# A change to a kernel

A Trainium2 kernel in Tile. Each change is traced through the code before it is run; then its result is given, and at the end why.

## The inputs

From the reference program:

~~~python
kernel_name = 'mk_seq_postln_d1_jaxref_r4_4c2e28'
~~~

The reference program's inputs, by name, type and shape:

~~~text
L0_attn_X: float32 [4, 2048, 256]
L0_attn_Wq: float32 [256, 256]
L0_attn_bq: float32 [256]
L0_attn_Wk: float32 [256, 256]
L0_attn_bk: float32 [256]
L0_attn_Wv: float32 [256, 256]
L0_attn_bv: float32 [256]
L0_ffn_router_w: float32 [256, 16]
L0_ffn_router_bias: float32 [16]
L0_ffn_expert_gate_w: float32 [15, 256, 128]
L0_ffn_expert_up_w: float32 [15, 256, 128]
L0_ffn_expert_down_w: float32 [15, 128, 256]
L0_ffn_conv_w: float32 [128, 256, 3]
L0_ffn_shared_up_w: float32 [256, 128]
L0_ffn_shared_down_w: float32 [128, 256]
~~~

## The kernel

This version passes the check below. Parts that the changes do not touch are left out, as marked.

~~~python
from contextlib import ExitStack
import concourse.bass as bass
import concourse.tile as tile
from concourse import mybir
from concourse.bass import ds
from concourse.masks import make_identity
from concourse._compat import with_exitstack
F32 = mybir.dt.float32
I32 = mybir.dt.int32
U32 = mybir.dt.uint32
AF = mybir.ActivationFunctionType
ALU = mybir.AluOpType
# ... lines 13 to 15 left out
P = 128
B, L, D = 4, 2048, 256
# ... lines 18 to 22 left out
E, NI = 16, 128
TB = 512
# ... lines 25 to 33 left out
    ident = pool.tile([P, P], F32, tag="ident", name="ident")
# ... lines 35 to 44 left out
        nc.vector.tensor_scalar(f, f, float(mul), None, op0=ALU.mult)
# ... lines 46 to 61 left out
    eps = pool.tile([P, 1], F32, tag="eps", name="eps")
# ... lines 63 to 71 left out
    def at_row(name, pairs, other=0.0):
# ... lines 73 to 89 left out
    turn = pool.tile([P, P], F32, tag="turn", name="turn")
    for a in range(2):
        half = slice(64 * a, 64 * a + 64)
# ... lines 93 to 111 left out
    c.update(ident=ident, j64=j64, base=base, modd=modd, meven=meven, iota=iota, eps=eps)
# ... lines 113 to 115 left out
    ident = c["ident"]
    with ExitStack() as st:
        wp = st.enter_context(tc.tile_pool(name="a_w", bufs=1))
        p2 = st.enter_context(tc.tile_pool(name="a_2", bufs=3))
# ... lines 120 to 138 left out
        for ch in range(NCHUNK):
# ... lines 140 to 143 left out
            xT = p2.tile([P, 2, TB], F32, tag="xT", name=f"xT{ch}")
# ... lines 145 to 179 left out
    ident, iota = c["ident"], c["iota"]
# ... lines 181 to 183 left out
        p2 = st.enter_context(tc.tile_pool(name="b_2", bufs=2))
# ... lines 185 to 192 left out
        for half in range(2):
# ... lines 194 to 225 left out
        norm = p1.tile([P, 32, NB], F32, tag="norm", name="norm")
        nc.vector.tensor_tensor(norm, low, bcast(rm, NB), op=ALU.subtract)
        lowe = p1.tile([P, 32, NB], F32, tag="lowe", name="lowe")
        nc.scalar.activation(lowe, norm, AF.Exp)
        nc.vector.tensor_tensor(norm, norm, rep(band, 32), op=ALU.add)
# ... lines 231 to 246 left out
        at = p1.tile([P, NSEL], U32, tag="at", name="at")
# ... lines 248 to 252 left out
        pos = p1.tile([P, NSEL], F32, tag="pos", name="pos")
# ... lines 254 to 288 left out
        nc.vector.tensor_copy(keep["rows"], codeT[:, 0:2, :, :])
# ... lines 290 to 310 left out
        nc.vector.tensor_tensor(norm, norm, bcast(thr2, NB), op=ALU.is_lt)
# ... lines 312 to 358 left out
        pg = st.enter_context(tc.tile_pool(name="c_g", bufs=3))
        p1 = st.enter_context(tc.tile_pool(name="c_1", bufs=1))
        p2 = st.enter_context(tc.tile_pool(name="c_2", bufs=2))
# ... lines 362 to 422 left out
            s["tiles"].append((sb, vt))
# ... lines 424 to 434 left out
            mt = p2.tile([P, 8, 33], F32, tag="mt", name=f"mt{g}")
# ... lines 436 to 440 left out
            sb, vt = s["tiles"][tp]
# ... lines 442 to 557 left out
        last = None
        for g in range(17):
            s = {"tiles": []}
# ... lines 561 to 585 left out
def prepare(tc, c, kf, x, weights, dram, nd, keep):
    nc = tc.nc
    ident = c["ident"]
    pe, dve, act, pool, sp = (
        InOrder(tc, e) for e in (nc.tensor, nc.vector, nc.scalar, nc.gpsimd, nc.sync)
    )
    with ExitStack() as st:
        wp = st.enter_context(tc.tile_pool(name="a_w", bufs=1))
        p1 = st.enter_context(tc.tile_pool(name="b_1", bufs=1))
        p2 = st.enter_context(tc.tile_pool(name="a_2", bufs=2))
        p4 = st.enter_context(tc.tile_pool(name="a_4", bufs=4))
# ... lines 597 to 599 left out
        pst = st.enter_context(tc.tile_pool(name="b_ps", bufs=1, space=PSUM))
# ... lines 601 to 607 left out
        for ch in range(3):
# ... lines 609 to 633 left out
        xT = wp.tile([P, 2, NT], F32, tag="xT", name="xT")
        xsum = wp.tile([P, 2, B * NB], F32, tag="xsum", name="xsum")
        def turn(ch):
            tok = slice(ch * TB, (ch + 1) * TB)
            xt = xts.pop(ch)
            for kc in range(2):
                pt = ps_t.tile([P, TB], F32, tag="pt", name=f"pt{ch}_{kc}")
                for j in range(4):
                    pe.transpose(
                        pt[:, j * P : (j + 1) * P], xt[:, j, kc * P : (kc + 1) * P], ident
                    )
                act.copy(xT[:, kc, tok], pt)
            dve.tensor_reduce(
                xsum[:, :, ch * 16 : ch * 16 + 16],
                xT[:, :, tok].rearrange("p k (n q) -> p k n q", q=BLK),
                axis=AX.X,
                op=ALU.add,
            )
# ... lines 652 to 694 left out
        for half in range(2):
# ... lines 696 to 710 left out
        norm = p1.tile([P, 32, NB], F32, tag="norm", name="norm")
# ... lines 712 to 825 left out
            at = p1.tile([P, R8], U32, tag="at", name="at")
# ... lines 827 to 832 left out
            pos = p1.tile([P, 2, R8], F32, tag="pos", name="pos")
# ... lines 834 to 950 left out
            dve.tensor_copy(keep["rows"][:, 0:2], coded[:, 0:2])
# ... lines 952 to 999 left out
        for ch in range(NCHUNK):
# ... lines 1001 to 1033 left out
def attend(tc, c, dram, keep, att, fills):
    nc = tc.nc
    ident = c["ident"]
    pe, dve, act, pool, sp = (
        InOrder(tc, e) for e in (nc.tensor, nc.vector, nc.scalar, nc.gpsimd, nc.sync)
    )
    def matmul(*args, **kw):
        return pe.matmul(*args, start=True, stop=True, **kw)
    rows_of = [dram[n].rearrange("n (h d) q -> (n h) (d q)", d=HD) for n in ("tabq", "tabk", "tabv")]
    NU = L // 256
    NX = L // P + 1
    NX0 = NX // 2 + 1
    GALL = 4 * B
    with ExitStack() as st:
        p1 = st.enter_context(tc.tile_pool(name="c_1", bufs=1))
        p2 = st.enter_context(tc.tile_pool(name="c_2", bufs=2))
        p3 = st.enter_context(tc.tile_pool(name="c_3", bufs=3))
        dp = st.enter_context(tc.tile_pool(name="c_d", bufs=1, space=DRAM))
        ps4 = st.enter_context(tc.tile_pool(name="c_p4", bufs=1, space=PSUM))
        ps2 = st.enter_context(tc.tile_pool(name="c_p2", bufs=1, space=PSUM))
        ps1 = st.enter_context(tc.tile_pool(name="c_p1", bufs=1, space=PSUM))
        NQ = 3
        KW = L + P
# ... lines 1057 to 1081 left out
        NO = 2
# ... lines 1083 to 1138 left out
            pa = ps4.tile([P, 4, 512], F32, tag="pa", name=f"pm{g}_{u}")
# ... lines 1140 to 1160 left out
            mt = p2.tile([32, P], F32, tag="mt", name=f"mt{g}_{h}")
# ... lines 1162 to 1169 left out
            pa = ps4.tile([P, 4, 512], F32, tag="pa", name=f"ps{g}_{u}")
# ... lines 1171 to 1219 left out
        tiles = {}
# ... lines 1221 to 1266 left out
                d["pa"] = ps2.tile([P, 2, 8, 2, 32], F32, tag="px", name=f"pS{k}")
# ... lines 1268 to 1446 left out
        def store_low(n):
            lv = keep["lw"].rearrange("p (c o b) x -> p b c o x", c=4, o=2)
# ... lines 1449 to 1455 stand in the diff
        def load_low(g, cc):
            b, i = g // 4, g % 4
            if cc == 0:
                groups[g]["lt"] = p1.tile([P, 16, 4, 18], F32, tag="lt", name=f"lt{g}")
            sp.dma_start(
# ... lines 1461 to 1519 left out
        TURN = 2 * NU
        plan = [[] for _ in range(TURN * (GALL + 3))]
        def put(slot, f, *args):
            plan[slot].append((f, args))
        OWN = {
            0: (0, 3, (6, 9, 10, 13)),
            1: (4, 7, (11, 14, 15, 18)),
# ... lines 1527 to 1560 stand in the diff
                put(z + scan, off_scan, g - 1)
                put(z + scan + 1, off_weights, g - 1)
                put(z + scale, off_scale, g - 1)
                put(z + at[0] - 2, off_hot, g - 1, 0)
                put(z + at[0] - 1, off_hot, g - 1, 1)
                for part in range(4):
# ... lines 1567 to 1586 stand in the diff
        for n in range(8):
            load(0, n)
        for k in range(NO):
# ... lines 1590 to 1602 left out
        for u in range(TURN // 2 * (GALL + 2)):
# ... lines 1604 to 1613 left out
            for f, args in plan[2 * u]:
                f(*args)
            if 0 <= us < NU * GALL:
                scores(us // NU, us % NU)
            if 0 <= uv < NU * GALL:
# ... lines 1619 to 1645 stand in the diff
    rw, rb, gw, uw, dw, cw, su, sd = w
    pe, dve, act, pool, sp = (
        InOrder(tc, e) for e in (nc.tensor, nc.vector, nc.scalar, nc.gpsimd, nc.sync)
    )
    with ExitStack() as st:
        wp = st.enter_context(tc.tile_pool(name="d_w", bufs=1))
        p1 = st.enter_context(tc.tile_pool(name="d_1", bufs=1))
        dp = st.enter_context(tc.tile_pool(name="d_d", bufs=1, space=DRAM))
        p2 = st.enter_context(tc.tile_pool(name="d_2", bufs=2))
# ... lines 1655 to 1661 stand in the diff
        ys = [dp.tile([TRASH[i], D], F32, tag=f"ys{i}", name=f"ys{i}") for i in range(NSEG)]
        accd = dp.tile([NT, D], F32, tag="accd", name="accd")
        dn = {}
        def load(ch):
            tok = ds(ch * TB, TB)
            d = dn[ch] = {}
            d["x"] = p3.tile([P, 4, D], F32, tag="xt", name=f"dx{ch}")
            sp.dma_start(out=d["x"], in_=x[tok, :].rearrange("(j p) f -> p j f", p=P))
            d["a"] = p3.tile([P, 4, D], F32, tag="at", name=f"da{ch}")
            sp.dma_start(out=d["a"], in_=att[tok, :].rearrange("(j p) f -> p j f", p=P))
        load(0)
        rwt = wp.tile([P, 2, E], F32, tag="rwt", name="rwt")
# ... lines 1674 to 1687 stand in the diff
        pool.affine_select(
            out=before, in_=before, pattern=[[1, P]], compare_op=ALU.is_gt, fill=0.0,
            base=0, channel_multiplier=-1,
        )
        trash = wp.tile([P, 2, max(SEGT)], F32, tag="trash", name="trash")
        pool.iota(
            trash, pattern=[[P, 2], [2 * P, max(SEGT)]], base=0, channel_multiplier=1,
            allow_small_or_imprecise_dtypes=True,
        )
        guw = wp.tile([P, NE, 2, 2 * NI], F32, tag="guw", name="guw")
        dwt = wp.tile([P, NE, D], F32, tag="dwt", name="dwt")
# ... lines 1699 to 1712 left out
            pm = ps_m.tile([P, TB], F32, tag="pm", name=f"pmc{k}")
# ... lines 1714 to 1720 left out
        segs = []
        seg_of = [i for i, n in enumerate(SEGS) for _ in range(n)]
        def begin(i):
            n = SEGT[i]
            def part(pl, tag, dt, k, *dims):
                size = k
                most = k * max(SEGT)
                for q in dims:
                    size, most = size * q, most * q
# ... lines 1730 to 1743 stand in the diff
            return segs[i], 4 * (ch - CH0[i])
# ... lines 1745 to 1790 stand in the diff
            pm = ps_m.tile([P, TB], F32, tag="pm", name=f"pmr{ch}")
            for j in range(4):
                o = pm[:, j * E : j * E + E]
                for k in range(2):
                    pe.matmul(
# ... lines 1796 to 1803 stand in the diff
            dve.tensor_reduce(sc[:, 0, :], pr, axis=AX.X, op=ALU.max)
            dve.tensor_tensor(pr, pr, bcast(sc[:, 0, :], E), op=ALU.subtract)
            act.activation(pr, pr, AF.Exp)
            d["pr"], d["sc"] = pr, sc
        def gate(ch):
# ... lines 1809 to 1828 stand in the diff
            pr, sc = d["pr"], d["sc"]
            dve.tensor_reduce(sc[:, 1, :], pr, axis=AX.X, op=ALU.add)
            dve.reciprocal(sc[:, 1, :], sc[:, 1, :])
            dve.tensor_tensor(pr, pr, bcast(sc[:, 1, :], E), op=ALU.mult)
            m8 = p2.tile([P, 4, 8], F32, tag="m8", name=f"m8_{ch}")
            i8 = p2.tile([P, 4, 8], U32, tag="i8", name=f"i8_{ch}")
            for j in range(4):
# ... lines 1836 to 1842 stand in the diff
            m8, i8, sc = d["m8"], d["i8"], d["sc"]
            f2 = p2.tile([P, 4, 2], F32, tag="f2", name=f"f2_{ch}")
            dve.tensor_copy(f2, i8[:, :, 0:2])
            dve.tensor_tensor(sc[:, 2, :], m8[:, :, 0], m8[:, :, 1], op=ALU.add)
            dve.tensor_scalar(sc[:, 2, :], sc[:, 2, :], 1e-6, None, op0=ALU.add)
            dve.reciprocal(sc[:, 2, :], sc[:, 2, :])
            for i in range(2):
                o = s["hot"][:, i, :, j0 : j0 + 4]
                dve.tensor_tensor(
                    o, bcast(iota[:, 0:E], 4), rep(f2[:, :, i], E), op=ALU.is_equal
                )
                wt = s["w"][:, i, j0 : j0 + 4]
# ... lines 1855 to 1900 stand in the diff
            sm = p1.tile([P, 6, E], F32, tag="plsm", name=f"plsm{i}")
            si = p1.tile([P, E], I32, tag="plsi", name=f"plsi{i}")
            end, start, tiles, tend, adj = (sm[:, q, :] for q in range(5))
# ... lines 1904 to 1911 left out
            dve.tensor_tensor(adj, tend, tiles, op=ALU.subtract)
            dve.scalar_tensor_tensor(
                adj, adj, float(P), start, op0=ALU.mult, op1=ALU.subtract
            )
# ... lines 1916 to 1925 stand in the diff
                dve.tensor_reduce(
                    pf, hot.rearrange("p e t -> p t e"), axis=AX.X, op=ALU.add
                )
                dve.tensor_copy(s["pos"][:, k, :], pf)
# ... lines 1930 to 1938 left out
            dve.tensor_scalar(tf, tf, float(NE - 1), None, op0=ALU.min)
            dve.tensor_copy(s["of"][:, 0:mt], tf)
        def scatter(i, t):
# ... lines 1942 to 1950 stand in the diff
                tc.declare_no_dep(
                    d.ins, group=f"scatter{i}", reason="no two choices have the same row"
                )
# ... lines 1954 to 1965 stand in the diff
                    d.ins, sent.name,
                    mybir.DependencyInfo(
                        mybir.DependencyClass.Sync, mybir.DependencyReason.DATA
# ... lines 1969 to 2040 stand in the diff
                    out=y, out_offset=None, in_=ys[seg_of[ch]],
                    in_offset=bass.IndirectOffsetOnAxis(
                        ap=s["back"][:, k, j0 + j : j0 + j + 1], axis=0
# ... lines 2044 to 2046 left out
        def final_sum(ch, j):
            s, j0 = place_of(ch)
            acc, got = fn[ch]["acc"], fn[ch]["got"]
            for k in range(2):
                dve.scalar_tensor_tensor(
                    acc[:, j, :], got[2 * j + k], s["w"][:, k, j0 + j : j0 + j + 1],
# ... lines 2053 to 2127 stand in the diff
    nc = tc.nc
    xf = x.flatten_outer_dims()
    of = out.flatten_outer_dims()
    cpool = ctx.enter_context(tc.tile_pool(name="const", bufs=1))
    dpool = ctx.enter_context(tc.tile_pool(name="dram", bufs=1, space=DRAM))
# ... lines 2133 to 2140 stand in the diff
    dram = {
        "qT": dpool.tile([D, NT], F32, tag="qT", name="qT"),
        "kT": dpool.tile([D, NT], F32, tag="kT", name="kT"),
        "tabq": dpool.tile([B * NB, D, BLK], F32, tag="tabq", name="tabq"),
        "tabk": dpool.tile([B * NB, D, BLK], F32, tag="tabk", name="tabk"),
        "tabv": dpool.tile([B * NB, D, BLK], F32, tag="tabv", name="tabv"),
        "v": dpool.tile([NT, H * 17], F32, tag="v", name="v"),
        "low": dpool.tile([B, 4, 4, NB // 4, 4, 18], F32, tag="low", name="low"),
        "list": dpool.tile([4, 16, NOFF], F32, tag="list", name="list"),
    }
    with tc.tile_pool(name="keepf", bufs=1) as kf:
        keep = {
            "rows": kf.tile([P, 3, OT, B], I32, tag="rows", name="rows"),
# ... lines 2154 to 2160 left out
        def fill(rows, n):
            return lambda eng: eng.dma_start(
                out=rows.rearrange("p n (k f) -> p (n k) f", f=64),
# ... lines 2164 to 2173 stand in the diff
            keep["flag"], min_val=0, max_val=1,
            skip_runtime_bounds_check_because="the result of a comparison",
# ... lines 2176 to 2178 left out
        with arms.Else():
            with ExitStack() as st:
# ... lines 2181 to 2197 left out
                with tc.tile_pool(name="sums", bufs=1) as sp:
# ... lines 2199 to 2213 left out
def kernel(**inputs):
# ... lines 2215 to 2220 left out
    arrays, args = {}, []
    for name in _INS:
        a = _np.ascontiguousarray(inputs[name])
        arrays[f"in_{name}_dram"] = a
        args.append(
            nc.dram_tensor(
# ... lines 2227 to 2236 left out
~~~

## The check

Each version is built for the chip and then run in the instruction-level simulator with its race detector on. The run must end, and the outputs must be finite and agree with the reference within bounds. A version can fail by a data race, a semaphore race, a deadlock, NaN or inf, wrong values, a read of memory that it has not written, or a refusal by the build. The simulator fills memory that was never written with NaN and refuses most reads of bytes that still belong to an earlier tile. Tile gives a tile its slot at its first write; tiles of one tag take their slots in the order in which the code first writes them, while other ready work may be reordered; a deadlock over slots is found when the kernel is built. The race detector takes semaphore waits and drains, with what follows from them, as order. Queue order serves between TensorE's matmuls and transposes, except in the row-tile case below; on another engine it does not order a compute instruction's write after an earlier compute instruction's read, whatever the distance. It also counts as data races, when nothing orders them, two engines on one PSUM bank and 32-partition quadrant, reads included; two matmuls from different row tiles of one tiling mode into one bank and quadrant; and two Pool instructions in which different Q7 cores both read or both write the same 16 partitions, the cores being counted from each operand's start partition. A wait on an engine's compute instruction covers its earlier compute instructions. Most reads of SBUF or PSUM bytes last written under another tensor's name are refused, padding included.

## Change 1, to the kernel above

~~~diff
--- before.py
+++ after.py
@@ -1449,7 +1449,7 @@
             for cc in range(4):
                 b, o, par = n // 4, n // 2 % 2, n % 2
                 dst = dram["low"][b, 2 * o + cc // 2, :, :, 2 * (cc % 2) + par, :]
-                sp.dma_start(
+                act.dma_start(
                     out=dst.rearrange("c w x -> w c x"),
                     in_=lv[par * 64 : par * 64 + 64, b, cc, o],
                 )
@@ -1527,34 +1527,41 @@
             2: (2, 5, (9, 12, 13, 16)),
             3: (0, 3, (7, 10, 11, 14)),
         }
-        for n in range(4 * B):
-            put(n, store_low, n)
-        for g in range(GALL + 2):
+        for g in range(0, GALL, 4):
             z, b, i = TURN * g, g // 4, g % 4
             if g < GALL and i == 0:
                 for t in range(OT):
                     k, at = b * OT + t, z + 7 * t
                     put(at, off_scores, k, 0)
-                    put(at, fetch, k + NO, 0)
+                    put(at + 2, fetch, k + NO, 0)
                     put(at + 1, off_v, k)
-                    put(at + 1, fetch, k + NO, 1)
+                    put(at + 3, fetch, k + NO, 1)
                     put(at + 1, off_scores, k, 1)
                     put(at + 2, off_exp, k)
-                    put(at + 2, fetch, k + NO, 2)
+                    put(at + 3, fetch, k + NO, 2)
                     put(at + 3, off_turn, k)
-                    put(at + 3, lay, k + NO, 0)
+                    put(at + 4, lay, k + NO, 0)
                     put(at + 4, off_values, k, 0)
-                    put(at + 4, lay, k + NO, 1)
+                    put(at + 5, lay, k + NO, 1)
                     put(at + 5, off_values, k, 1)
                     put(at + 5, take, k + NO, 0)
                     put(at + 6, off_store, k)
                     put(at + 6, take, k + NO, 1)
+        dense = {n for n, items in enumerate(plan) if any(f is off_scores for f, _ in items)}
+        def quiet(slot, f, *args):
+            while slot in dense:
+                slot += 1
+            put(slot, f, *args)
+        for n in range(4 * B):
+            put(n, store_low, n)
+        for g in range(GALL + 2):
+            z, b, i = TURN * g, g // 4, g % 4
             if g < GALL:
                 put(z + 11, lay_max, g, 0)
                 put(z + TURN + 2, lay_max, g, 1)
                 if g + 1 < GALL:
                     for n in range(8):
-                        put(z + n + 2, load, g + 1, n)
+                        quiet(z + n + 2, load, g + 1, n)
             if 0 < g <= GALL:
                 scan, scale, at = OWN[i]
                 put(z + scan, off_pen, g - 1)
@@ -1567,20 +1574,20 @@
                     put(z + at[part], off_sum, g - 1, part)
                 if g % 2 == 1:
                     for part in range(4):
-                        put(z + 2 + 2 * part, load_v, g - 1, 1, part)
+                        quiet(z + 2 + 2 * part, load_v, g - 1, 1, part)
             if g < GALL and g % 2 == 0:
                 for part in range(4):
-                    put(z + 11 + part, load_v, g, 0, part)
+                    quiet(z + 11 + part, load_v, g, 0, part)
             if g > 1:
                 put(z + 8, merge_exp, g - 2)
                 put(z + 9, merge_weights, g - 2)
                 put(z + 11, merge_band, g - 2)
-                put(z + 12, merge_end, g - 2)
+                quiet(z + 12, merge_end, g - 2)
             if 0 < g <= GALL:
                 for cc in range(4):
-                    put(z + 13 + cc, load_low, g - 1, cc)
+                    quiet(z + 13 + cc, load_low, g - 1, cc)
         for n, f in enumerate(fills):
-            put(TURN * GALL + 6 + n, f, sp)
+            put(TURN * GALL + 1 + n, f, sp)
         lists = {}
         begin(0)
         patterns(0)
@@ -1619,27 +1626,14 @@
                 values(uv // NU, uv % NU)
             for f, args in plan[2 * u + 1]:
                 f(*args)
-def normalise(nc, pool, eps, z, out, name):
-    st = pool.tile([P, 4, 6], F32, tag="ln_st", name=f"ln_st{name}")
-    mv = pool.tile([P, 4, 2], F32, tag="ln_mv", name=f"ln_mv{name}")
-    for j in range(4):
-        nc.vector.bn_stats(st[:, j, :], z[:, j, :])
-        nc.vector.bn_aggr(mv[:, j, :], st[:, j, :])
-    rs = pool.tile([P, 4], F32, tag="ln_rs", name=f"ln_rs{name}")
-    nc.scalar.activation(rs, mv[:, :, 1], AF.Sqrt, bias=eps)
-    nc.vector.reciprocal(rs, rs)
-    for j in range(4):
-        nc.vector.tensor_scalar(
-            out[:, j, :], z[:, j, :], mv[:, j, 0:1], rs[:, j : j + 1],
-            op0=ALU.subtract, op1=ALU.mult,
-        )
 NE = E - 1
-SEGS = (3, 4, 5, 4)
+SEGS = (3, 5, 5, 3)
 NSEG = len(SEGS)
 CH0 = [sum(SEGS[:i]) for i in range(NSEG)]
 SEGT = [n * TB // P for n in SEGS]
-MAXT = [(2 * n * TB + NE * (P - 1)) // P for n in SEGS]
+MAXT = [((2 * n * TB + NE * (P - 1)) // P + 1) // 2 * 2 for n in SEGS]
 TRASH = [n * P for n in MAXT]
+SORTED = [max(TRASH[i::2]) for i in range(2)]
 def experts(tc, c, x, att, w, xs, out):
     nc = tc.nc
     ident, iota, eps = c["ident"], c["iota"], c["eps"]
@@ -1655,7 +1649,8 @@
         p3 = st.enter_context(tc.tile_pool(name="d_3", bufs=3))
         p4 = st.enter_context(tc.tile_pool(name="d_4", bufs=4))
         px = st.enter_context(tc.tile_pool(name="d_x", bufs=2))
-        pg = st.enter_context(tc.tile_pool(name="d_g", bufs=6))
+        pr1 = st.enter_context(tc.tile_pool(name="d_r", bufs=9))
+        pg = st.enter_context(tc.tile_pool(name="d_g", bufs=7))
         ps_m = st.enter_context(tc.tile_pool(name="d_pm", bufs=2, space=PSUM))
         ps_h = st.enter_context(tc.tile_pool(name="d_ph", bufs=2, space=PSUM))
         ps_y = st.enter_context(tc.tile_pool(name="d_py", bufs=2, space=PSUM))
@@ -1674,14 +1669,16 @@
         act.dma_start(out=rwt, in_=rw.rearrange("(k p) e -> p k e", p=P))
         rbt = wp.tile([P, E], F32, tag="rbt", name="rbt")
         act.dma_start(out=rbt, in_=rb.unsqueeze(0).to_broadcast([P, E]))
-        cwn = wp.tile([P, D, 3], F32, tag="cwn", name="cwn")
+        cwn = p3.tile([P, 4 * D], F32, tag="facc", name="cwn")[:, 0 : 3 * D].rearrange(
+            "p (f t) -> p f t", t=3
+        )
         act.dma_start(out=cwn, in_=cw)
         sut = wp.tile([P, 2, NI], F32, tag="sut", name="sut")
         act.dma_start(out=sut, in_=su.rearrange("(k p) i -> p k i", p=P))
         sdt = wp.tile([P, D], F32, tag="sdt", name="sdt")
         act.dma_start(out=sdt, in_=sd)
         load(1)
-        ones = wp.tile([P, 512], F32, tag="ones", name="ones")
+        ones = wp.tile([P, E * max(SEGT)], F32, tag="ones", name="ones")
         dve.memset(ones, 1.0)
         before = wp.tile([P, P], F32, tag="before", name="before")
         pool.memset(before, 1.0)
@@ -1730,14 +1727,14 @@
                 t = pl.tile([P, most], dt, tag=tag, name=f"{tag}{i}")
                 return t[:, 0 : size * n]
             segs.append({
-                "x1": part(px, "x1", F32, 1, D).rearrange("p (t f) -> p t f", f=D),
+                "x1": {},
                 "hot": part(px, "hot", F32, 2, E).rearrange("p (k e t) -> p k e t", k=2, e=E),
                 "cnt": part(px, "cnt", F32, 1, E).rearrange("p (e t) -> p e t", e=E),
-                "w": part(p3, "w", F32, 2).rearrange("p (k t) -> p k t", k=2),
-                "pos": part(p3, "pos", I32, 2).rearrange("p (k t) -> p k t", k=2),
-                "back": part(p3, "back", I32, 2).rearrange("p (k t) -> p k t", k=2),
+                "w": part(p4, "w", F32, 2).rearrange("p (k t) -> p k t", k=2),
+                "pos": part(p4, "pos", I32, 2).rearrange("p (k t) -> p k t", k=2),
+                "back": part(p4, "back", I32, 2).rearrange("p (k t) -> p k t", k=2),
                 "sent": [],
-                "of": px.tile([1, max(MAXT)], I32, tag="of", name=f"of{i}"),
+                "of": p3.tile([1, max(MAXT)], I32, tag="of", name=f"of{i}"),
             })
         def place_of(ch):
             i = seg_of[ch]
@@ -1745,46 +1742,68 @@
         def add(ch):
             d = dn[ch]
             (pool if ch else dve).tensor_tensor(d["x"], d["x"], d["a"], op=ALU.add)
-        def stats(z, name):
+        def stats(z, name, root):
             s = p3.tile([P, 4, 6], F32, tag="ln_st", name=f"ln_st{name}")
             mv = p3.tile([P, 4, 2], F32, tag="ln_mv", name=f"ln_mv{name}")
             for j in range(4):
                 dve.bn_stats(s[:, j, :], z[:, j, :])
             for j in range(4):
                 dve.bn_aggr(mv[:, j, :], s[:, j, :])
-            rs = p3.tile([P, 4], F32, tag="ln_rs", name=f"ln_rs{name}")
-            act.activation(rs, mv[:, :, 1], AF.Sqrt, bias=eps)
-            return mv, rs
-        def scale(z, o, mv, rs):
-            dve.reciprocal(rs, rs)
+            if root:
+                rs = p3.tile([P, 2, 4], F32, tag="ln_rs", name=f"ln_rs{name}")
+                act.activation(rs[:, 0], mv[:, :, 1], AF.Sqrt, bias=eps)
+                return mv, rs
+            return mv, None
+        def rsqrt(ln, name):
+            mv, rs = ln
+            if rs is not None:
+                dve.reciprocal(rs[:, 0], rs[:, 0])
+                y = rs[:, 0]
+            else:
+                rs = p3.tile([P, 2, 4], F32, tag="ln_rs", name=f"ln_rs{name}")
+                y, t = rs[:, 0], rs[:, 1]
+                v = p3.tile([P, 4], F32, tag="ln_v", name=f"ln_v{name}")
+                dve.tensor_scalar(v, mv[:, :, 1], 1e-5, None, op0=ALU.add)
+                yi = y.bitcast(I32)
+                dve.tensor_scalar(yi, v.bitcast(I32), 1, None, op0=ALU.logical_shift_right)
+                dve.tensor_scalar(yi, yi, -1.0, 1597463007.0, op0=ALU.mult, op1=ALU.add)
+                dve.tensor_scalar(v, v, -0.5, None, op0=ALU.mult)
+                for _ in range(3):
+                    dve.tensor_tensor(t, y, y, op=ALU.mult)
+                    dve.tensor_tensor(t, t, v, op=ALU.mult)
+                    dve.scalar_tensor_tensor(y, t, 1.5, y, op0=ALU.add, op1=ALU.mult)
+            dve.scalar_tensor_tensor(rs[:, 1], mv[:, :, 0], -1.0, y, op0=ALU.mult, op1=ALU.mult)
+            return rs
+        def scale(z, o, rs):
             for j in range(4):
-                dve.tensor_scalar(
-                    o[:, j, :], z[:, j, :], mv[:, j, 0:1], rs[:, j : j + 1],
-                    op0=ALU.subtract, op1=ALU.mult,
+                act.activation(
+                    o[:, j, :], z[:, j, :], AF.Identity,
+                    bias=rs[:, 1, j : j + 1], scale=rs[:, 0, j : j + 1],
                 )
         def norm_stats(ch):
             d = dn[ch]
-            d["ln"] = stats(d["x"], f"a{ch}")
+            d["ln"] = stats(d["x"], f"a{ch}", ch < SEGS[0])
+        def norm_root(ch):
+            dn[ch]["ln"] = rsqrt(dn[ch]["ln"], f"a{ch}")
         def norm(ch):
             s, j0 = place_of(ch)
             d = dn[ch]
-            d["x1"] = s["x1"][:, j0 : j0 + 4, :]
-            scale(d["x"], d["x1"], *d["ln"])
-        def turn_x(ch):
+            x1 = d["x1"] = pr1.tile([P, 4, D], F32, tag="x1", name=f"dx1_{ch}")
+            for j in range(4):
+                s["x1"][j0 + j] = x1[:, j, :]
+            scale(d["x"], x1, d["ln"])
+        def turn_x(ch, k):
             d = dn[ch]
-            xT = p3.tile([P, 2, TB + 2], F32, tag="xT", name=f"dxT{ch}")
-            if ch % (L // TB) == 0:
-                pool.memset(xT[:, :, 0:2], 0.0)
-            else:
-                pool.tensor_copy(xT[:, :, 0:2], dn[ch - 1]["xT"][:, :, TB : TB + 2])
-            d["xT"] = xT
-            for k in range(2):
-                pm = ps_m.tile([P, TB], F32, tag="pm", name=f"pmx{ch}_{k}")
-                for j in range(4):
-                    pe.transpose(
-                        pm[:, j * P : j * P + P], d["x1"][:, j, k * P : k * P + P], ident
-                    )
-                act.copy(xT[:, k, 2 : TB + 2], pm)
+            if k == 0:
+                xT = d["xT"] = p3.tile([P, 2, TB + 2], F32, tag="xT", name=f"dxT{ch}")
+                if ch % (L // TB) == 0:
+                    pool.memset(xT[:, :, 0:2], 0.0)
+                else:
+                    pool.tensor_copy(xT[:, :, 0:2], dn[ch - 1]["xT"][:, :, TB : TB + 2])
+            pm = ps_m.tile([P, TB], F32, tag="pm", name=f"pmx{ch}_{k}")
+            for j in range(4):
+                pe.transpose(pm[:, j * P : j * P + P], d["x1"][:, j, k * P : k * P + P], ident)
+            act.copy(d["xT"][:, k, 2 : TB + 2], pm)
         def logits(ch):
             d = dn[ch]
             xT = d["xT"]
@@ -1796,8 +1815,8 @@
                         o, lhsT=xT[:, k, 2 + j * P : 2 + j * P + P], rhs=rwt[:, k, :],
                         start=k == 0, stop=k == 1,
                     )
-            pr = p2.tile([P, 4, E], F32, tag="pr", name=f"pr{ch}")
-            sc = p2.tile([P, 6, 4], F32, tag="sc", name=f"sc{ch}")
+            pr = p3.tile([P, 4, E], F32, tag="pr", name=f"pr{ch}")
+            sc = p4.tile([P, 6, 4], F32, tag="sc", name=f"sc{ch}")
             dve.tensor_tensor(
                 pr, pm[:, 0 : 4 * E].rearrange("p (j e) -> p j e", e=E), rep(rbt, 4), op=ALU.add
             )
@@ -1809,20 +1828,23 @@
             d = dn[ch]
             xT = d["xT"]
             gp = ps_h.tile([P, TB], F32, tag="gp", name=f"gp{ch}")
-            up = ps_h.tile([P, TB], F32, tag="up", name=f"up{ch}")
             for i in range(6):
                 tap, k = i // 2, i % 2
                 pe.matmul(
                     gp, lhsT=cwt[:, k, tap, :], rhs=xT[:, k, tap : tap + TB],
                     start=i == 0, stop=i == 5,
                 )
+            d["h"] = p3.tile([P, TB], F32, tag="sg", name=f"sg{ch}")
+            act.activation(d["h"], gp, AF.Silu)
+        def up(ch):
+            d = dn[ch]
+            pu = ps_h.tile([P, TB], F32, tag="up", name=f"up{ch}")
             for k in range(2):
                 pe.matmul(
-                    up, lhsT=sut[:, k, :], rhs=xT[:, k, 2 : TB + 2], start=k == 0, stop=k == 1
-                )
-            sg = p2.tile([P, TB], F32, tag="sg", name=f"sg{ch}")
-            act.activation(sg, gp, AF.Silu)
-            d["h"], d["up"] = sg, up
+                    pu, lhsT=sut[:, k, :], rhs=d["xT"][:, k, 2 : TB + 2],
+                    start=k == 0, stop=k == 1,
+                )
+            dve.tensor_tensor(d["h"], d["h"], pu, op=ALU.mult)
         def route(ch):
             s, j0 = place_of(ch)
             d = dn[ch]
@@ -1836,7 +1858,6 @@
                 dve.max(out=m8[:, j, :], in_=pr[:, j, :])
                 dve.max_index(i8[:, j, :], m8[:, j, :], pr[:, j, :])
             d["m8"], d["i8"] = m8, i8
-            dve.tensor_tensor(d["h"], d["h"], d["up"], op=ALU.mult)
         def route_end(ch):
             s, j0 = place_of(ch)
             d = dn[ch]
@@ -1855,46 +1876,47 @@
                 dve.tensor_tensor(wt, m8[:, :, i], sc[:, 2, :], op=ALU.mult)
                 dve.tensor_tensor(sc[:, 3 + i, :], wt, o[:, NE, :], op=ALU.mult)
                 dve.tensor_tensor(wt, wt, sc[:, 3 + i, :], op=ALU.subtract)
-            dve.tensor_tensor(sc[:, 5, :], sc[:, 3, :], sc[:, 4, :], op=ALU.add)
+            dve.scalar_tensor_tensor(
+                sc[:, 5, :], sc[:, 3, :], 1.0, sc[:, 4, :], op0=ALU.add, op1=ALU.add
+            )
             dve.tensor_tensor(
                 s["cnt"][:, :, j0 : j0 + 4],
                 s["hot"][:, 0, :, j0 : j0 + 4],
                 s["hot"][:, 1, :, j0 : j0 + 4],
                 op=ALU.add,
             )
-        def residual(ch):
-            d = dn[ch]
-            x1, share = d["x1"], d["sc"][:, 5, :]
-            acc = d["acc"] = p3.tile([P, 4, D], F32, tag="acc", name=f"acc{ch}")
-            for j in range(4):
-                dve.scalar_tensor_tensor(
-                    acc[:, j, :], x1[:, j, :], share[:, j : j + 1], x1[:, j, :],
-                    op0=ALU.mult, op1=ALU.add,
-                )
         def down(ch, half):
             d = dn[ch]
-            h, acc = d["h"], d["acc"]
+            if half == 0:
+                d["acc"] = p2.tile([P, 4, D], F32, tag="acc", name=f"acc{ch}")
+            h, acc, x1, share = d["h"], d["acc"], d["x1"], d["sc"][:, 5, :]
             py = ps_y.tile([P, 2, D], F32, tag="py", name=f"py{ch}_{half}")
             for jj in range(2):
                 j = 2 * half + jj
                 pe.matmul(
-                    py[:, jj, :], lhsT=h[:, j * P : j * P + P], rhs=sdt,
-                    start=True, stop=True,
-                )
-            a2 = acc[:, 2 * half : 2 * half + 2, :]
-            dve.tensor_tensor(a2, a2, py, op=ALU.add)
+                    py[:, jj, :], lhsT=h[:, j * P : j * P + P], rhs=sdt, start=True, stop=True
+                )
+            for jj in range(2):
+                j = 2 * half + jj
+                dve.scalar_tensor_tensor(
+                    acc[:, j, :], x1[:, j, :], share[:, j : j + 1], py[:, jj, :],
+                    op0=ALU.mult, op1=ALU.add,
+                )
             if half == 1:
-                act.dma_start(
+                sp.dma_start(
                     out=accd[ds(ch * TB, TB), :].rearrange("(j p) f -> p j f", p=P), in_=acc
                 )
+        def count(i):
+            s, n = segs[i], E * SEGT[i]
+            cnt = s["cnt"].rearrange("p e t -> p (e t)")
+            pa = s["pa"] = ps_h.tile([P, TB], F32, tag="gp", name=f"pla{i}")
+            pe.matmul(pa[:, 0:n], lhsT=before, rhs=cnt, start=True, stop=True)
+            pb = s["pb"] = ps_h.tile([P, TB], F32, tag="up", name=f"plb{i}")
+            pe.matmul(pb[:, 0:n], lhsT=ones[:, 0:P], rhs=cnt, start=True, stop=True)
         def place(i):
-            s, nt, mt = segs[i], SEGT[i], MAXT[i]
+            s, nt = segs[i], SEGT[i]
             n = E * nt
-            cnt = s["cnt"].rearrange("p e t -> p (e t)")
-            pa = ps_m.tile([P, TB], F32, tag="pm", name=f"pla{i}")
-            pe.matmul(pa[:, 0:n], lhsT=before, rhs=cnt, start=True, stop=True)
-            pb = ps_m.tile([P, TB], F32, tag="pm", name=f"plb{i}")
-            pe.matmul(pb[:, 0:n], lhsT=ones[:, 0:P], rhs=cnt, start=True, stop=True)
+            pa, pb = s.pop("pa"), s.pop("pb")
             run2 = p1.tile([P, E * max(SEGT)], F32, tag="run", name=f"run{i}")[:, 0:n]
             run = run2.rearrange("p (e t) -> p e t", e=E)
             dve.tensor_tensor_scan(run2, ones[:, 0:n], pb[:, 0:n], 0.0, ALU.mult, ALU.add)
@@ -1916,10 +1938,14 @@
             dve.tensor_tensor(run2, run2, pb[:, 0:n], op=ALU.subtract)
             dve.tensor_tensor(run2, run2, pa[:, 0:n], op=ALU.add)
             dve.tensor_tensor(run, run, bcast(adj, nt), op=ALU.add)
+            s["place"] = run, tend
+        def place_end(i):
+            s, nt, mt = segs[i], SEGT[i], MAXT[i]
+            run, tend = s.pop("place")
             for k in range(2):
                 hot = s["hot"][:, k]
                 dve.tensor_scalar(
-                    run[:, NE, :], trash[:, k, 0:nt], float(TRASH[i]), None, op0=ALU.add
+                    run[:, NE, :], trash[:, k, 0:nt], float(SORTED[i % 2]), None, op0=ALU.add
                 )
                 dve.tensor_tensor(hot, hot, run, op=ALU.mult)
                 pf = p1.tile([P, max(SEGT)], F32, tag="pf", name=f"pf{i}_{k}")[:, 0:nt]
@@ -1942,9 +1968,9 @@
             s = segs[i]
             for k in range(2):
                 d = nc.gpsimd.indirect_dma_start(
-                    out=xs[i],
+                    out=xs[i % 2],
                     out_offset=bass.IndirectOffsetOnAxis(ap=s["pos"][:, k, t : t + 1], axis=0),
-                    in_=s["x1"][:, t, :],
+                    in_=s["x1"][t],
                     in_offset=None,
                 )
                 tc.keep_in_program_order(d)
@@ -1954,12 +1980,13 @@
                 tc.add_to_no_dep_group(f"scatter{i}", d.ins)
                 s["sent"].append(d.ins)
         PE = mybir.EngineType.PE
-        tiles = {}
-        def rows(i, t):
+        pairs = {}
+        def rows(i, q):
             assert len(segs[i]["sent"]) == 2 * SEGT[i]
-            xr = p4.tile([P, 2, D], F32, tag="xr", name=f"xr{i}_{t}")
+            xr = p3.tile([P, 2, D], F32, tag="xr", name=f"xr{i}_{q}")
             d = sp.dma_start(
-                out=xr, in_=xs[i][t * P : (t + 2) * P, :].rearrange("(j p) f -> p j f", p=P)
+                out=xr,
+                in_=xs[i % 2][2 * q * P : 2 * (q + 1) * P, :].rearrange("(j p) f -> p j f", p=P),
             )
             for sent in segs[i]["sent"]:
                 tc.add_manual_dep(
@@ -1969,72 +1996,76 @@
                     ),
                     reason="a tile's rows come from any of the scatters",
                 )
+            pairs[i, q] = {"x": xr}
+        def turn(i, q):
+            d = pairs[i, q]
+            pm = ps_m.tile([P, TB], F32, tag="pm", name=f"sT{i}_{q}")
             for j in range(2):
-                tiles[i, t + j] = {"x": xr[:, j, :]}
-        def turn(i, t):
-            d = tiles[i, t]
-            pm = ps_m.tile([P, TB], F32, tag="pm", name=f"sT{i}_{t}")
-            for k in range(2):
-                pe.transpose(pm[:, k * P : k * P + P], d["x"][:, k * P : k * P + P], ident)
-            xT = p4.tile([P, 2, P], F32, tag="sxT", name=f"sxT{i}_{t}")
-            act.copy(xT.rearrange("p k n -> p (k n)"), pm[:, 0 : 2 * P])
-            d["xT"] = xT
-        def inner(i, t):
-            d = tiles[i, t]
-            e = nc.values_load(
-                segs[i]["of"][0:1, t : t + 1], engines=[PE], min_val=0, max_val=NE - 1,
-                skip_runtime_bounds_check_because="clamped to the last expert, and a count",
-            )
-            d["e"] = e
-            gu = ps_h.tile([P, TB], F32, tag="gp" if t % 2 else "up", name=f"gu{i}_{t}")
-            for k in range(2):
+                for k in range(2):
+                    pe.transpose(
+                        pm[:, (2 * j + k) * P : (2 * j + k + 1) * P],
+                        d["x"][:, j, k * P : k * P + P], ident,
+                    )
+            xT = d["xT"] = p2.tile([P, 2, 2, P], F32, tag="sxT", name=f"sxT{i}_{q}")
+            act.copy(xT.rearrange("p j k n -> p (j k n)"), pm)
+        def inner(i, q, n):
+            d = pairs[i, q]
+            gu = ps_h.tile([P, 2, 2 * NI], F32, tag="gp" if n % 2 else "up", name=f"gu{i}_{q}")
+            d["e"] = []
+            for j in range(2):
+                t = 2 * q + j
+                e = nc.values_load(
+                    segs[i]["of"][0:1, t : t + 1], engines=[PE], min_val=0, max_val=NE - 1,
+                    skip_runtime_bounds_check_because="clamped to the last expert, and a count",
+                )
+                d["e"].append(e)
+                for k in range(2):
+                    pe.matmul(
+                        gu[:, j, :], lhsT=d["xT"][:, j, k, :],
+                        rhs=guw[:, ds(e, 1), k, :].rearrange("p o i -> p (o i)"),
+                        start=k == 0, stop=k == 1,
+                    )
+            sg = p2.tile([P, 2, NI], F32, tag="ssg", name=f"ssg{i}_{q}")
+            act.activation(sg, gu[:, :, 0:NI], AF.Silu)
+            d["sg"], d["gu"] = sg, gu
+        def inner_end(i, q):
+            d = pairs[i, q]
+            h = d["h"] = p2.tile([P, 2, NI], F32, tag="sh", name=f"sh{i}_{q}")
+            dve.tensor_tensor(h, d.pop("sg"), d.pop("gu")[:, :, NI : 2 * NI], op=ALU.mult)
+        def turn_h(i, q):
+            d = pairs[i, q]
+            pm = ps_m.tile([P, TB], F32, tag="pm", name=f"hT{i}_{q}")
+            for j in range(2):
+                pe.transpose(pm[:, j * P : j * P + P], d["h"][:, j, :], ident)
+            hT = d["hT"] = p2.tile([NI, 2, P], F32, tag="hT", name=f"shT{i}_{q}")
+            dve.tensor_copy(hT.rearrange("p j n -> p (j n)"), pm[:, 0 : 2 * P])
+        sent_back = {}
+        def outer(i, q):
+            d = pairs.pop((i, q))
+            py = ps_y.tile([P, 2, D], F32, tag="py", name=f"sy{i}_{q}")
+            for j in range(2):
                 pe.matmul(
-                    gu[:, 0 : 2 * NI], lhsT=d["xT"][:, k, :],
-                    rhs=guw[:, ds(e, 1), k, :].rearrange("p o i -> p (o i)"),
-                    start=k == 0, stop=k == 1,
-                )
-            sg = p3.tile([P, NI], F32, tag="ssg", name=f"ssg{i}_{t}")
-            act.activation(sg, gu[:, 0:NI], AF.Silu)
-            d["sg"], d["gu"] = sg, gu
-        def inner_end(i, t):
-            d = tiles[i, t]
-            h = p3.tile([P, NI], F32, tag="sh", name=f"sh{i}_{t}")
-            dve.tensor_tensor(h, d.pop("sg"), d.pop("gu")[:, NI : 2 * NI], op=ALU.mult)
-            d["h"] = h
-        def turn_h(i, t):
-            d = tiles[i, t]
-            pm = ps_m.tile([P, TB], F32, tag="pm", name=f"hT{i}_{t}")
-            pe.transpose(pm[:, 0:P], d["h"], ident)
-            hT = p3.tile([NI, P], F32, tag="hT", name=f"shT{i}_{t}")
-            dve.tensor_copy(hT, pm[:, 0:P])
-            d["hT"] = hT
-        both = {}
-        def outer(i, t):
-            d = tiles.pop((i, t))
-            py = ps_y.tile([P, 2, D], F32, tag="py", name=f"sy{i}_{t}")
-            pe.matmul(
-                py[:, 0, :], lhsT=d["hT"],
-                rhs=dwt[:, ds(d["e"], 1), :].rearrange("p o f -> p (o f)"),
-                start=True, stop=True,
-            )
-            if t % 2 == 0:
-                both[i] = p3.tile([P, 2, D], F32, tag="sy", name=f"ysb{i}_{t}")
-            act.copy(both[i][:, t % 2], py[:, 0, :])
-            if t % 2 == 1:
-                sp.dma_start(
-                    out=ys[i][(t - 1) * P : (t + 1) * P, :].rearrange("(j p) f -> p j f", p=P),
-                    in_=both[i],
-                )
+                    py[:, j, :], lhsT=d["hT"][:, j, :],
+                    rhs=dwt[:, ds(d["e"][j], 1), :].rearrange("p o f -> p (o f)"),
+                    start=True, stop=True,
+                )
+            both = p2.tile([P, 2, D], F32, tag="sy", name=f"ysb{i}_{q}")
+            act.copy(both, py)
+            sp.dma_start(
+                out=ys[i][2 * q * P : 2 * (q + 1) * P, :].rearrange("(j p) f -> p j f", p=P),
+                in_=both,
+            )
+            sent_back[i] = sent_back.get(i, 0) + 1
         fn = {}
         def final_load(ch):
             fn[ch] = {"got": []}
-            acc = fn[ch]["acc"] = p3.tile([P, 4, D], F32, tag="acc", name=f"facc{ch}")
+            acc = fn[ch]["acc"] = p3.tile([P, 4, D], F32, tag="facc", name=f"facc{ch}")
             sp.dma_start(
                 out=acc, in_=accd[ds(ch * TB, TB), :].rearrange("(j p) f -> p j f", p=P)
             )
         def final_gather(ch, j):
             s, j0 = place_of(ch)
-            assert (seg_of[ch], MAXT[seg_of[ch]] - 1) not in tiles and seg_of[ch] in both
+            assert sent_back[seg_of[ch]] == MAXT[seg_of[ch]] // 2
             for k in range(2):
                 y = pg.tile([P, D], F32, tag=f"y{k}", name=f"y{ch}_{j}_{k}")
                 pool.indirect_dma_start(
@@ -2053,75 +2084,88 @@
                     acc[:, j, :], op0=ALU.mult, op1=ALU.add,
                 )
         def final_stats(ch):
-            fn[ch]["ln"] = stats(fn[ch]["acc"], f"b{ch}")
+            fn[ch]["ln"] = stats(fn[ch]["acc"], f"b{ch}", False)
+        def final_root(ch):
+            fn[ch]["ln"] = rsqrt(fn[ch]["ln"], f"b{ch}")
         def final_norm(ch):
             d = fn.pop(ch)
             ot = p3.tile([P, 4, D], F32, tag="at", name=f"dot{ch}")
-            scale(d["acc"], ot, *d["ln"])
+            scale(d["acc"], ot, d["ln"])
             act.dma_start(
                 out=out[ds(ch * TB, TB), :].rearrange("(j p) f -> p j f", p=P), in_=ot
             )
-        LEAD = 27
-        order = [(i, t) for i in range(NSEG) for t in range(MAXT[i])]
+        LEAD = 21
+        order = [(i, q) for i in range(NSEG) for q in range(MAXT[i] // 2)]
         end = LEAD + len(order)
-        DENSE = ((0, 4, 8), (12, 18, 28, 34), (66, 70, 74, 78, 82), (112, 117, 122, 127))
-        FINAL = (
-            (69, 76, 83), (115, 123, 143, 151), (169, 177, 185, 193, 201),
-            tuple(end + 4 + 4 * n for n in range(4)),
-        )
-        plan = {}
-        def put(slot, f, *args):
+        LEAD = 21
+        DENSE = ((1, 3, 5), (7, 9, 11, 14, 17), (22, 26, 31, 35, 40), (45, 50, 55))
+        FINAL = ((46, 51, 56), (76, 80, 84, 88, 92), (96, 99, 102, 105, 108), tuple(end + 2 + 2 * n for n in range(3)))
+        PACE = (3, 2, 2, 2)
+        early, late = {}, {}
+        def put(plan, slot, f, *args):
             plan.setdefault(max(slot, 0), []).append((f, args))
         for n in range(3):
-            put(5 + 3 * n, load_weights, 5 * n)
+            put(early, 3 + 4 * n, load_weights, 5 * n)
         for i in range(NSEG):
-            put(DENSE[i][0] - 5, begin, i)
+            put(early, DENSE[i][0] - 1, begin, i)
             for n, z in enumerate(DENSE[i]):
                 ch = CH0[i] + n
+                y = z + (i > 0)
                 if ch > 1:
-                    put(z - 5, load, ch)
-                put(z - 1, add, ch)
-                put(z, norm_stats, ch)
-                put(z + 1, norm, ch)
-                put(z + 2, turn_x, ch)
-                put(z + 3, logits, ch)
-                put(z + 4, gate, ch)
-                put(z + 4, route, ch)
-                put(z + 5, route_end, ch)
-                put(z + 6, residual, ch)
-                put(z + 7, down, ch, 0)
-                put(z + 8, down, ch, 1)
-            z = DENSE[i][-1] + 6
-            put(z, place, i)
+                    put(early, z - 5, load, ch)
+                put(early, z - 2 if ch > 3 else z - 1, add, ch)
+                put(early, z, norm_stats, ch)
+                if i == 0:
+                    put(early, z, norm_root, ch)
+                    put(late, z, norm, ch)
+                else:
+                    put(early, z + 1, norm_root, ch)
+                    put(late, z + 1, norm, ch)
+                put(late, y + 1, turn_x, ch, 0)
+                put(late, y + 2, turn_x, ch, 1)
+                put(late, y + 3, logits, ch)
+                put(late, y + 4, gate, ch)
+                put(early, y + 5, route, ch)
+                put(early, y + 6, route_end, ch)
+                put(late, y + 5, up, ch)
+                put(late, y + 7, down, ch, 0)
+                put(late, y + 8, down, ch, 1)
+            z = DENSE[i][-1] + 6 + (i > 0)
+            put(late, z, count, i)
+            put(early, z + 1, place, i)
+            put(early, z + 2, place_end, i)
             for t in range(SEGT[i]):
-                put(z + 1 + t // 2, scatter, i, t)
+                put(early, z + 2 + t // PACE[i], scatter, i, t)
             for n, z in enumerate(FINAL[i]):
                 ch = CH0[i] + n
-                put(z, final_load, ch)
+                put(early, z, final_load, ch)
                 for j in range(4):
-                    put(z + j, final_gather, ch, j)
+                    put(early, z + (j if i == NSEG - 1 else j // 2), final_gather, ch, j)
                 for j in range(4):
-                    put(z + j + 5, final_sum, ch, j)
-                put(z + 9, final_stats, ch)
-                put(z + 10, final_norm, ch)
-        for slot in range(max(max(plan), end + 5) + 1):
+                    put(early, z + 3 + j, final_sum, ch, j)
+                put(early, z + 7, final_stats, ch)
+                put(early, z + 8, final_root, ch)
+                put(late, z + 8, final_norm, ch)
+        def pair(n):
+            return order[n] if 0 <= n < len(order) else None
+        for slot in range(max(max(early), max(late), end + 3) + 1):
             n = slot - LEAD
-            def tile_at(k):
-                return order[k] if 0 <= k < len(order) else None
-            if tile_at(n + 6) and (n + 6) % 2 == 0:
-                rows(*tile_at(n + 6))
-            if tile_at(n - 4):
-                outer(*tile_at(n - 4))
-            if tile_at(n):
-                inner(*tile_at(n))
-            for f, args in plan.get(slot, ()):
+            if pair(n + 3):
+                rows(*pair(n + 3))
+            for f, args in early.get(slot, ()):
                 f(*args)
-            if tile_at(n):
-                inner_end(*tile_at(n))
-            if tile_at(n + 2):
-                turn(*tile_at(n + 2))
-            if tile_at(n - 2):
-                turn_h(*tile_at(n - 2))
+            if pair(n):
+                inner(*pair(n), n)
+            if pair(n + 1):
+                turn(*pair(n + 1))
+            if pair(n - 2):
+                outer(*pair(n - 2))
+            if pair(n):
+                inner_end(*pair(n))
+            for f, args in late.get(slot, ()):
+                f(*args)
+            if pair(n - 1):
+                turn_h(*pair(n - 1))
 @with_exitstack
 def kernel_body(ctx: ExitStack, tc, x, wq, bq, wk, bk, wv, bv, *rest):
     *moe, out = rest
@@ -2133,8 +2177,8 @@
     c = constants(nc, cpool)
     att = dpool.tile([NT, D], F32, tag="att", name="att")
     xs = [
-        dpool.tile([TRASH[i] + 2 * P * SEGT[i], D], F32, tag=f"xs{i}", name=f"xs{i}")
-        for i in range(NSEG)
+        dpool.tile([SORTED[i] + 2 * P * max(SEGT[i::2]), D], F32, tag=f"xs{i}", name=f"xs{i}")
+        for i in range(2)
     ]
     nd = dpool.tile([B * H, NB * NB], F32, tag="nd", name="nd")
     weights = ((wq, bq), (wk, bk), (wv, bv))
@@ -2164,10 +2208,10 @@
                 in_=zero.to_broadcast([P, n * (D // 64), 64]),
             )
         fills = []
-        for i in range(NSEG):
-            rows = xs[i][0 : TRASH[i], :].rearrange("(p n) f -> p n f", p=P)
-            for t0 in range(0, MAXT[i], 10):
-                n = min(10, MAXT[i] - t0)
+        for i in range(2):
+            rows = xs[i][0 : SORTED[i], :].rearrange("(p n) f -> p n f", p=P)
+            for t0 in range(0, SORTED[i] // P, 5):
+                n = min(5, SORTED[i] // P - t0)
                 fills.append(fill(rows[:, t0 : t0 + n], n))
         prepare(tc, c, kf, xf, weights, dram, nd, keep)
         flag = nc.values_load(
~~~

### Trace

1. Diff in order.
- `store_low` moves from `sp` to `act`.
- The `off_*` puts are registered first, with `fetch`/`lay` later; `quiet` pushes `load`, `load_v`, `merge_end`, `load_low` past slots holding `off_scores`; fills start at `TURN*GALL+1`.
- `normalise` is deleted; `SEGS=(3,5,5,3)`, `MAXT` rounded to even, `SORTED` new.
- Pools: `d_r` (9), `d_g` 7; `cwn` shares tag `facc`; `ones` is 320 wide; `x1` per chunk; `w`, `pos`, `back` in p4, `of` in p3.
- `rsqrt` gets a Newton form on VectorE; `scale` moves to ScalarE; `residual` folds into `down`; `count`/`place`/`place_end` split.
- Expert tiles are handled in pairs; `xs` has two buffers; new slot tables.

2. Constants. SEGT = 12,20,20,12. MAXT: 3 chunks give (3072+1905)//128 = 38; 5 give 7025//128 = 54; both even. Pairs are 19,27,27,19 = 92, end = 113. TRASH = 4864 or 6912; both SORTED are 6912. Discard rows reach 6912 + 2·128·20 − 1, exactly the last row of `xs`. `ys[i]` keeps TRASH[i] rows; the line that forms `back` is left out.

3. Attend plan. NU = 8, TURN = 16, GALL = 16. Fills: 54 in fives gives 11 per buffer, 22 in all, slots 257 to 278. The loop covers 0 to 287, so each fill is issued. `rows` is sliced to `n` and passed as an argument, so no late binding.

4. Does `quiet` push a load beyond its reader? Dense slots come in pairs 7 apart, so a push is at most 2 slots. `load(g+1,7)` at z+9 goes to z+11 at worst, before z+16. `load_v(g,0,3)` goes from 14 to 16 at z=0. Part 0 at slot 11, an odd slot run after `values` of its u, means `values(0,0)` starts at slot 12 or later, and part 3 is for later keys. The offset of `uv` is left out.

5. The tag `lt` has one slot. At g=5, z=80, `merge_end` goes 92→94 and `load_low` 93→94 (dense at 92, 93). Within slot 94 `merge_end` is put first. Program order holds. `store_low` occupies slots 0 to 15 and the first `load_low` is at 29 or later, through DRAM tile `low`, which Tile tracks across engines. ScalarE's queue may issue DMAs by the Trainium skill's DMA page.

6. `fetch` at at+2, at+3, at+3; `lay` at+4, at+5; `take` at+5, at+6. In slot at+5 `lay 1` is put before `take 0`. Chain order survives; bodies are left out.

7. Is `xs[0]` overwritten too early? `rows` for pair k runs at slot k+18: segment 0 at 18–36, 1 at 37–63, 2 at 64–90, 3 at 91–109. Scatters: segment 0 at 13–16, 1 at 26–35, 2 at 49–58, 3 at 64–69. Scatter 2 follows segment 0's last read (36 < 49); scatter 3 follows segment 1's (63 < 64). `len(segs[i]["sent"]) == 2 * SEGT[i]` holds before 18, 37, 64, 91. The reads of `rows` are in no scatter group, so the first later scatter waits for them, and Pool issues the others behind that wait. Unscattered rows hold zeros or old finite rows, never gathered with weight.

8. `x1`, nine slots. Chunk 9 writes at slot 27; chunk 0 was scattered at 13–14. Chunk 12 at 41 takes chunk 3's slot, scattered at 26–27; chunk 15 at 56 takes chunk 6's, scattered by 33. Every freeing access lies earlier in program order, so no slot cycle.

9. Other rings. `sc` (4): chunk 4 writes in slot 13, chunk 0 ended at 9. `sg` (3): chunk 3 at 12, chunk 0 ended at 9. `xT` (3): chunk 3 at 9, chunk 0's `up` at 6. `xt`: chunk 3 loads at 2 after norm at 1. `facc` (3): 88 follows 84, 105 follows 104, 117 follows 113. `y` (7): in segment 2 the eighth gather comes at z+4, after sums at z+3 and z+4. `xr` (3): rows k+3 at k+21, `turn` at k+20. `hT` is read by `outer` before `turn_h` takes the next.

10. PSUM. m, h, y pools use 2+4+2 = 8 banks. `gu` is 2·256 fp32, one bank; j=0's group is complete before j=1's start clears the bits, so nothing is lost. `count` takes gp and up in late slot z; `place` reads them early in z+1. After `count(0)` in slot 11 comes only `logits(3)`, on pm; `gate(3)` is at 12. After `count(1)` in 24 comes `turn_x(8)`, also pm.

11. `final_gather` asserts `sent_back`. `outer` of pair k is at k+23: 41, 68, 95, 114 against gathers from 46, 76, 96, 115. All met, one of them by a single slot.

12. Operands. `down` passes one PSUM tensor, `py`, with `x1` in SBUF; legal. `sc[:,5]` is now (sc3+1)+sc4, so x1·share+py equals the old x1·share+x1+py. Activation takes [P,1] scale and bias; −mean·y matches `z*y - mean*y`.

13. Newton form. The shift is on raw int32; then −1·yi + 1597463007 goes through fp32, which rounds by up to 64 units at 2^30. Against a seed error of percents that is nothing, and three steps with v = −0.5(var+1e-5) converge to fp32 level. `y`, `t`, `v` are written before being read.

14. `cwn` is written by the ScalarE DMA and read before the first `facc` at slot 46, which its DMA fills entirely. `ones` serves n = 320 and 128. `place_end` receives `run, tend`; whether lines 1930–1938 name another local of `place`, or unseen code calls `normalise`, cannot be read here.

15. Space, bytes per partition. wp 53344 with cwt; p3 63432; p2 23104; p4 2304; px 7680; `d_r` 36864; `d_g` 14336; p1 roughly 2000 to 5500 with hidden tiles. About 203000 to 206600, plus constants of a few thousand, against about 212992 usable by the Trainium skill's SBUF page. Net growth is near 3 KB. It appears to fit, but hidden tiles prevent a full total.

16. Weighing. No printed line yields a race, stale read, cycle or wrong sum. The riskiest access is scatter 3 into `xs[1]`, closed by rows of segment 1 ending at slot 63 before slot 64. Remaining doubt is the space and left-out names, both build refusals. The forecast is a pass.

Verdict before the run: it passes the check (chance of passing: 77 in 100).

### Result

The version passed the check. It also gave the right result on a Trainium2 chip.

## Why change 1 passed

A near version deadlocked:

~~~text
DeadlockException: Deadlock detected!
Tile w3_45917 (needed by I-46488, InstTensorTensor from kernel.py::585) is waiting for a slot of tag 'w' of pool 'd_3' (bufs=3); all of that tag's slots are held by w0_43467, w1_43612, w2_44383.
If the tiles on a line above must be live at the same time, raise bufs= for their tag or give some of them another tag.
  line 2247, in kernel: with _tile.TileContext(nc) as tc:
~~~

From that version to this one (the hunks that bear on the fault; 7 others are left out):

~~~diff
--- before.py
+++ after.py
@@ -1731,7 +1731,7 @@
                 "hot": part(px, "hot", F32, 2, E).rearrange("p (k e t) -> p k e t", k=2, e=E),
                 "cnt": part(px, "cnt", F32, 1, E).rearrange("p (e t) -> p e t", e=E),
-                "w": part(p3, "w", F32, 2).rearrange("p (k t) -> p k t", k=2),
-                "pos": part(p3, "pos", I32, 2).rearrange("p (k t) -> p k t", k=2),
-                "back": part(p3, "back", I32, 2).rearrange("p (k t) -> p k t", k=2),
+                "w": part(p4, "w", F32, 2).rearrange("p (k t) -> p k t", k=2),
+                "pos": part(p4, "pos", I32, 2).rearrange("p (k t) -> p k t", k=2),
+                "back": part(p4, "back", I32, 2).rearrange("p (k t) -> p k t", k=2),
                 "sent": [],
                 "of": p3.tile([1, max(MAXT)], I32, tag="of", name=f"of{i}"),
@@ -2076,5 +2099,5 @@
         end = LEAD + len(order)
         LEAD = 21
-        DENSE = ((1, 3, 5), (7, 9, 11, 13, 16), (21, 26, 31, 36, 41), (46, 51, 56))
+        DENSE = ((1, 3, 5), (7, 9, 11, 14, 17), (22, 26, 31, 35, 40), (45, 50, 55))
         FINAL = ((46, 51, 56), (76, 80, 84, 88, 92), (96, 99, 102, 105, 108), tuple(end + 2 + 2 * n for n in range(3)))
         PACE = (3, 2, 2, 2)
~~~

The easiest break is the ring behind a segment's `"w"`. `route_end` first writes it, and `final_sum` still reads it after the segment's rows return. `FINAL[0]` is `(46, 51, 56)` and sums are put at `z + 3 + j`, so w0's last read is in slot 62. Chunk 13 opens segment 3: `DENSE[3][0]` is 45, so by `y = z + (i > 0)` and `put(early, y + 6, route_end, ch)` its `route_end` writes w3 in slot 52, behind chunk 0's four sums and ahead of the other eight of w0's twelve. All four tiles are then live, and `part(p4, "w", F32, 2)` gives four slots to four segments, so none is reused.

The near version had `part(p3, "w", F32, 2)`, three slots. Its `DENSE[3][0]` of 46 puts the write in slot 53 if the offset is the same there, still before w0's sums of slots 54 to 62. The message names this: w3 needs a slot of tag `w` in `d_3`, held by w0, w1 and w2. The waiting InstTensorTensor is likely `dve.tensor_tensor(wt, m8[:, :, i], sc[:, 2, :], op=ALU.mult)`. Those sums stand later on `dve`, which likely keeps code order (the body of `InOrder` is left out), so w0 could not be released. The deciding rule is the message's: tiles live together need that many slots. One slot's shift in `DENSE` would not have cured it; moving `"w"` alone without the rest is not run.

The trace in hindsight. No step closed the deciding ring. Step 1 lists `w` in p4, but steps 8 and 9 walk other rings and omit it, so step 16's "No printed line yields a race, stale read, cycle" lacked that check.

Step 10, "comes only `logits(3)`", is false: `turn_x(4, 0)` is also in late slot 11, likewise on `pm`, so its conclusion stands. Step 11, "one of them by a single slot", is false: two are, 95 against 96 and 114 against 115.

Step 1's "The `off_*` puts are registered first" holds only for those of the new first loop: `off_pen`, `off_scan`, `off_sum` and others stay in the later one.

Steps 3 and 7 recount correctly, and so does step 15 but for the padding of p3's tiles to 32 bytes. Steps 4 and 5 rest on the left-out `OT` and reader bodies; step 15's `p1` range was a guess. The pass settles the space doubt and the left-out-name doubt of step 14.

To carry over. When a schedule lets a later segment start before an earlier one's final sums, compare each per-segment tile's last reader with the first write that would reuse its slot, and count the tiles live between them against `bufs`.
